# A change to a kernel

A Trainium2 kernel in raw Bass. Each change is traced through the code before it is run; then its result is given, and at the end why.

## The inputs

The reference program's inputs, by name, type and shape:

~~~text
x: float32 [32, 128, 128]
ctx_1024: float32 [32, 128, 128]
L0_attn_wq: float32 [16, 128, 8]
L0_attn_bq: float32 [16, 1, 8]
L0_attn_wk: float32 [16, 128, 8]
L0_attn_bk: float32 [16, 1, 8]
L0_attn_wv: float32 [16, 128, 8]
L0_attn_bv: float32 [16, 1, 8]
L0_attn_wo: float32 [128, 128]
L0_attn_bo: float32 [128]
L0_xattn_Wk: float32 [8, 8]
L0_xattn_Wq: float32 [8, 8]
L0_xattn_Wv: float32 [8, 8]
L0_xattn_Wo: float32 [128, 128]
L0_ffn_W1: float32 [512, 128]
L0_ffn_b1: float32 [512]
L0_ffn_W2: float32 [128, 512]
L0_ffn_b2: float32 [128]
~~~

## The kernel

This version passes the check below. Parts that the changes do not touch are left out, as marked.

~~~python
import struct
from contextlib import ExitStack
import concourse.bass as bass
from concourse import mybir
F32 = mybir.dt.float32
F16 = mybir.dt.float16
BF16 = mybir.dt.bfloat16
ALU = mybir.AluOpType
ACT = mybir.ActivationFunctionType
AXX = mybir.AxisListType.X
AX2 = mybir.AxisListType.XY
RMAX = bass.bass_isa.ReduceOp.max
B, S, D, H, E = 32, 128, 128, 16, 8
FF = 512
HALVES = 2
HH = H // HALVES
HQ = 4
PAIR = 2 * S
PAIRS = B // 2
SCALE = float(E) ** -0.5
EPS = 1e-5
NTERM = 3
GROUPS = 4
GROUPS_HALF = GROUPS // HALVES
GROUP_ROWS = 32
MAX_AT = GROUP_ROWS - 1
ROW_STEP = 4
MROW = 256.0
Q_PARTS = (0, 0, 1)
K_PARTS = (0, 1, 0)
MAGIC = 12582912.0
NAMES = ("sq", "sk", "cq", "ck")
NHC = FF // 128
CH = 1024
NCH = B * S // CH
NU = NCH * NHC
NG = B // 4
RNG, TOP, SC, INV, ZR, ZU, ZP, LO, HI, OUT, ROUT, EOUT = range(12)
INT_TOP = 32000.0
INVERSE_AT, X_SCALES, H_SCALES = 5, 11, 24
DVE_ALONE = (1, 3, 7, 11)
INT_ORDER = [u for c in range(NCH) for u in sorted(range(c * NHC, (c + 1) * NHC), key=lambda u: u not in DVE_ALONE)]
LEAD_PAIRS = 5
ORDER = [("S", i) for i in range(LEAD_PAIRS)]
for _i in range(PAIRS - LEAD_PAIRS):
    ORDER += [("C", _i), ("S", LEAD_PAIRS + _i)]
ORDER += [("C", _i) for _i in range(PAIRS - LEAD_PAIRS, PAIRS)]
RING = 4
LOADS = 2
TASKS = 2 * B
FIRST_SLOT, LAST_SLOT = -5, TASKS + 3
QK_AT, V_AT, CK_AT, FILL_AT, VC_AT, BIAS_AT = 5, 4, 5, 4, 3, -1
XT_AT, XN_AT, CT_AT, CN_AT = 7, 3, 8, 6
EXT_AT = [(4 * i, 4) for i in range(B // 4 - 1)] + [(B - 4, 2), (B - 2, 2)]
NEXT = len(EXT_AT)
EXT_SLOTS = {TASKS - 2: (0, 1), TASKS - 1: (2, 3), TASKS: (4, 5), TASKS + 1: (6,), TASKS + 2: (7,)}
class Task:
    def __init__(self, kind, m, pos):
        self.kind, self.m, self.pos = kind, m, pos
        self.pair, self.half = divmod(m, 2)
        self.ring = self.pair % RING
        self.par = pos % 2
    @property
    def q(self):
        return "sq" if self.kind == "S" else "cq"
    @property
    def k(self):
        return "sk" if self.kind == "S" else "ck"
SEQ = [Task(kind, 2 * i + half, 2 * at + half) for at, (kind, i) in enumerate(ORDER) for half in range(2)]
S_POS = {t.m: t.pos for t in SEQ if t.kind == "S"}
C_POS = {t.m: t.pos for t in SEQ if t.kind == "C"}
S_FIRST = {S_POS[2 * i]: i for i in range(PAIRS)}
C_FIRST = {C_POS[2 * i]: i for i in range(PAIRS)}
def task(k):
    return SEQ[k] if 0 <= k < TASKS else None
def tasks_to(k):
    return min(max(k + 1, 0), TASKS)
def s_to(k):
    return sum(p <= k for p in S_POS.values())
def over_slots(slot):
    for k in range(FIRST_SLOT, LAST_SLOT + 1):
        slot(k)
def decoder_layer(nc, xT, xN, cT, cN, wq, wk, wv, bq, bk, bv, woT_u, bo, Wk, Wq, Wv, woT_x,
                  w1T, b1, w2T, b2, out):
    with ExitStack() as ctx:
        def sb(name, shape, dt=F32):
            return ctx.enter_context(nc.sbuf_tensor(name, shape, dt))
        def sem(name):
            return ctx.enter_context(nc.semaphore(name))
        ident, ident_b = sb("ident", [128, 128]), sb("ident_b", [128, 128], BF16)
# ... lines 91 to 100 left out
        g_cross = sb("g_cross", [128, D])
        zero_col = sb("zero_col", [128, 1])
        eps_col, magic_col = sb("eps_col", [128, 1]), sb("magic_col", [128, 1])
        minus_half = sb("minus_half", [128, 1])
        w1_sb, w2_sb = sb("w1_sb", [128, FF]), sb("w2_sb", [128, FF])
        w1_q, w2_q = sb("w1_q", [128, FF], BF16), sb("w2_q", [128, FF], BF16)
        w_abs, w_abs_all = sb("w_abs", [128, 2]), sb("w_abs_all", [128, 2])
        w_scale, w_inv = sb("w_scale", [128, 2]), sb("w_inv", [128, 2])
        b1_sb, b2_wide = sb("b1_sb", [128, NHC]), sb("b2_wide", [128, D])
        arena_h = sb("arena_h", [128, NHC * B * S])
        arena_q = sb("arena_q", [128, NHC * B * S // 2])
        xT_in = [sb(f"xT_in{i}", [128, PAIR]) for i in range(LOADS)]
        cT_in = [sb(f"cT_in{i}", [128, PAIR]) for i in range(LOADS)]
# ... lines 114 to 118 left out
        parts = {n: sb(f"parts_{n}", [128, 2, PAIR], F16) for n in NAMES}
        words = HQ * PAIR // 2
        stack_words = {n: [arena_h[:, (RING * i + r) * words:(RING * i + r + 1) * words] for r in range(RING)]
                       for i, n in enumerate(NAMES)}
        stack = {n: [w.bitcast(F16).rearrange("r (a t) -> r a t", a=HQ) for w in stack_words[n]] for n in NAMES}
        x1_all = arena_q[:, 0:B * D].rearrange("p (b d) -> p b d", b=B)
        v_words = {"S": arena_q[:, B * D:2 * B * D], "C": arena_h[:, RING * 4 * words:RING * 4 * words + B * D]}
# ... lines 126 to 129 left out
        def v_places(words_, i, first, count):
            return words_.rearrange("p (b i j c) -> p b i j c", i=2, j=4, c=32)[:, :, i, :, first:first + count]
        def v_pair(kind, ring):
            return v_words[kind][:, 2 * ring * v_tile:2 * (ring + 1) * v_tile]
# ... lines 134 to 144 left out
        x2_ext = sb("x2_ext", [128, 2, NEXT])
        hT = arena_h[:, :].rearrange("p (c t) -> p c t", c=NHC)
        hq = arena_q[:, :].bitcast(BF16).rearrange("p (c t) -> p c t", c=NHC)
        xqT = sb("xqT", [128, B * S], BF16)
        x_magic = [sb(f"x_magic{i}", [128, CH]) for i in range(2)]
        x_int = [sb(f"x_int{i}", [128, CH], BF16) for i in range(2)]
        ext, ext_all = [sb(f"ext{i}", [128, 2]) for i in range(2)], [sb(f"ext_all{i}", [128, 2]) for i in range(2)]
        qs = [sb(f"quant{i}", [128, 12]) for i in range(2)]
        h_ext = sb("h_ext", [128, 2, NU])
        y_out = [sb(f"y_out{i}", [128, 4, D]) for i in range(4)]
        o_stats, o_mv = sb("o_stats", [128, 8, 6]), [sb(f"o_mv{i}", [128, 8, 2]) for i in range(2)]
        o_ln, o_raw = [sb(f"o_ln{i}", [128, 8]) for i in range(2)], [sb(f"o_raw{i}", [128, 8]) for i in range(2)]
        o_newt = [sb(f"o_newt{i}", [128, 4, 8]) for i in range(2)]
        ident_out = sb("ident_out", [128, 128])
        ps = ctx.enter_context(nc.psum_tensor("ps", [128, 8 * 512], F32))
        def bank(i, n=1):
            return ps[:, 512 * i:512 * (i + n)]
        ps_s1 = bank(0, 2)
        ps_s2 = bank(2, 2)
        ps_u = bank(4)
        ps_t = bank(5)
        ps_x = bank(6)
        ps_o = bank(7)
        ps_w = bank(2)
        w_q, w_k, w_v, w_b = sem("wq_landed"), sem("wk_landed"), sem("wv_landed"), sem("bq_bk_landed")
        w_out, w_cross, w_ffn = sem("w_out_landed"), sem("w_cross_landed"), sem("w_ffn_landed")
        s_xT = [sem(f"xT_landed{i}") for i in range(LOADS)]
        s_cT = [sem(f"cT_landed{i}") for i in range(LOADS)]
        s_xN = [sem(f"xN_landed{i}") for i in range(RING)]
        s_cN = [sem(f"cN_landed{i}") for i in range(LOADS)]
        s_stack = {n: [sem(f"stack_{n}{i}_landed") for i in range(RING)] for n in NAMES}
        s_maxrow = [sem(f"max_row_landed{i}") for i in range(2)]
        s_out = [sem(f"out_stored{i}") for i in range(4)]
        b_turned, b_ready = sem("bq_bk_turned"), sem("bq_bk_ready")
        wg_ready, cleared, c_cleared = sem("group_weights_ready"), sem("self_stacks_cleared"), sem("cross_stacks_cleared")
        masks, columns, v_ready = sem("masks_ready"), sem("columns_ready"), sem("v_tiles_ready")
        mask_step, v_zeroed = sem("mask_step"), sem("v_zeroed")
        blks, pe_setup, folded = sem("blocks_ready"), sem("setup_products_done"), sem("folded_weights_ready")
        w_ready, w_step, dve_step = sem("w_abs_ready"), sem("w_quant_step"), sem("dve_step")
        p1, p2, pv = sem("scores_done"), sem("shifted_done"), sem("pv_done")
        mt, tu, ta, oo, tx = (sem("max_turned"), sem("u_turned"), sem("att_turned"), sem("o_done"),
                              sem("x1_turned"))
        pqk, pvv, pck = sem("qk_projected"), sem("v_projected"), sem("ck_projected")
        mx, rs, an, yy, bs, ag = (sem("max_done"), sem("recip_done"), sem("att_done"), sem("y_done"),
                                  sem("stats_done"), sem("mean_var_done"))
        ve, rq, xn = sem("var_eps_done"), sem("rstd_done"), sem("x_new_done")
        ex, mte, ue, tae, txe = (sem("exp_done"), sem("max_rows_out"), sem("u_out"), sem("attT_out"),
                                 sem("cq_full_out"))
        eqk, evv, eck = sem("qk_full_out"), sem("v_out"), sem("ck_full_out")
        split_hi = {n: sem(f"split_hi_{n}") for n in NAMES}
        split_done = {n: sem(f"split_{n}") for n in NAMES}
        xb, vc, mm = sem("x_bias_done"), sem("v_ctx_done"), sem("min_max_done")
        f_ext, f_all = sem("extremes_done"), sem("extremes_shared")
        f_xm, f_xi, f_xt, f_xo = (sem("x_magic_done"), sem("x_int_done"), sem("x_int_turned"), sem("xqT_done"))
        f_h, f_g, f_mx = sem("ffn1_done"), sem("gelu_done"), sem("h_extreme_done")
        f_hm, f_hd, f_hi = sem("h_magic_act"), sem("h_magic_dve"), sem("h_int_done")
        f_b, f_id, f_y = sem("x2_bias_done"), sem("ident_out_done"), sem("ffn2_done")
        f_bs, f_ag, f_ln, f_rx, f_nw = (sem("o_stats_done"), sem("o_mean_var_done"), sem("o_ln_done"),
                                        sem("o_raw_done"), sem("o_newton_step"))
# ... lines 204 to 211 left out
        def by_group(tile):
            return tile.rearrange("p (e g a) -> p g e a", g=GROUPS, a=HQ)
        def in_groups(tile):
            return tile.rearrange("p (g e a) -> p g e a", g=GROUPS, a=HQ)
        def need(eng, semaphore, count):
            if count > 0:
                eng.wait_ge(semaphore, count)
        def landed(i, ring, each=16):
            return (i // ring + 1) * each
        def split(eng, name, full, i):
            hi, lo = parts[name][:, 0, :], parts[name][:, 1, :]
            if i > 0:
                eng.wait_ge(s_stack[name][(i - 1) % RING], landed(i - 1, RING, 16 * NTERM))
            eng.tensor_tensor(hi, full, zero_col[:, 0:1].broadcast_to([128, PAIR]), ALU.add).then_inc(split_hi[name], 1)
            eng.wait_ge(split_hi[name], i + 1)
            eng.tensor_tensor(lo, full, hi, ALU.subtract).then_inc(split_done[name], 1)
        @block.sync
        def _(sp):
# ... lines 230 to 247 left out
            def fill(name, which, i):
                sp.wait_ge(split_done[name], i + 1)
                for t, part in enumerate(which):
                    sp.dma_start(stack[name][i % RING][t::ROW_STEP, :, :],
                                 parts[name][:, part, :]).then_inc(s_stack[name][i % RING], 16)
            def ring_free(pos, i):
                if i >= RING:
                    sp.wait_ge(p2, 2 * pos[2 * (i - RING) + 1] + 2)
# ... lines 256 to 261 left out
            def setup_loads():
                for dst, src in ((bv_sb, bv), (wo_self, woT_u), (bo_wide, bo.partition_broadcast(128))):
                    sp.dma_start(dst[:, :], src).then_inc(w_out, 16)
                load_xN(0)
                sp.dma_start(wo_raw[:, :], woT_x).then_inc(w_cross, 16)
                for j, w in enumerate((Wk, Wq, Wv)):
                    sp.dma_start(small_w[:, j, :], w.unsqueeze(0).broadcast_to([H, E, E])).then_inc(w_cross, 16)
            def ffn_loads():
                sp.dma_start(w1_sb[:, :], w1T).then_inc(w_ffn, 16)
                sp.dma_start(w2_sb[:, :].rearrange("p (c n) -> p c n", c=NHC),
                             w2T.rearrange("(c p) n -> p c n", p=128)).then_inc(w_ffn, 16)
                sp.dma_start(b1_sb[:, :], b1).then_inc(w_ffn, 16)
                sp.dma_start(b2_wide[:, :], b2.partition_broadcast(128)).then_inc(w_ffn, 16)
            def slot(k):
                nxt = task(k + 1)
                self_fill, cross_fill = S_FIRST.get(k + FILL_AT), C_FIRST.get(k + FILL_AT)
                if self_fill is not None:
                    if self_fill < RING:
                        sp.wait_ge(cleared, 1 if self_fill == 0 else 2)
                    ring_free(S_POS, self_fill)
                    fill("sq", Q_PARTS, self_fill)
                    if self_fill == 0:
                        setup_loads()
                if cross_fill is not None:
                    if cross_fill < RING:
                        sp.wait_ge(c_cleared, 1)
                    ring_free(C_POS, cross_fill)
                    fill("ck", K_PARTS, cross_fill)
                if nxt is not None:
                    sp.wait_ge(mte, nxt.pos + 1)
                    sp.dma_start(stack[nxt.q][nxt.ring][MAX_AT::GROUP_ROWS, :, nxt.half * S:nxt.half * S + S],
                                 max_rows[nxt.par][:, :]).then_inc(s_maxrow[nxt.par], 16)
                if self_fill is not None and self_fill > 0:
                    fill("sk", K_PARTS, self_fill)
                if cross_fill is not None:
                    fill("cq", Q_PARTS, cross_fill)
                for at, first, load in ((XT_AT, S_FIRST, load_xT), (XN_AT, S_FIRST, load_xN),
                                        (CT_AT, C_FIRST, load_cT), (CN_AT, C_FIRST, load_cN)):
                    i = first.get(k + at)
                    if i is not None and not (load is load_xT and i < LOADS) and not (load is load_xN and i == 0):
                        load(i)
                if k == -2:
                    ffn_loads()
            over_slots(slot)
            for g in range(NG):
                if g < NG - 1:
                    sp.wait_ge(f_za, g + 1)
                else:
                    sp.wait_ge(f_zd, 1)
                sp.dma_start(out[4 * g:4 * g + 4].rearrange("b s d -> s b d"), y_out[g % 4][:, :, :]).then_inc(s_out[g % 4], 16)
            for i in range(4):
                sp.wait_ge(s_out[i], 16 * (NG // 4))
        @block.gpsimd
        def _(pool):
            pool.memset(one_cell[:, :], 1.0)
            pool.memset(zero_col[:, :], 0.0)
            pool.memset(eps_col[:, :], EPS)
            pool.memset(minus_half[:, :], -0.5)
            pool.memset(magic_col[:, :], MAGIC).then_inc(columns, 1)
            pool.memset(ident[:, :], 0.0)
            pool.memset(head_mask[:, :, :], 1.0).then_inc(mask_step, 1)
            pool.wait_ge(mask_step, 1)
# ... lines 324 to 328 left out
            pool.affine_select(out=head_mask[:, :, :], in_=head_mask[:, :, :], compare_op=ALU.is_ge, fill=0.0,
                               base=E - 1, pattern=[[E, H], [0, E]], channel_multiplier=-1).then_inc(masks, 1)
            def v_ones(words_):
                for i in range(2):
                    last = pool.memset(v_places(words_, i, 16 * i + E, E), 1.0)
                last.then_inc(v_ready, 1)
            pool.wait_ge(v_zeroed, 1)
            v_ones(v_pair("S", 0))
            rest = v_words["S"][:, 2 * v_tile:]
            pool.memset(rest, 0.0).then_inc(v_zeroed, 1)
            pool.wait_ge(v_zeroed, 2)
            v_ones(rest)
            def cross_setup():
                pool.memset(v_words["C"], 0.0).then_inc(v_zeroed, 1)
                pool.wait_ge(v_zeroed, 3)
                v_ones(v_words["C"])
                for name, value in (("ck", MROW), ("cq", 0.0)):
                    at = RING * NAMES.index(name) * words
                    last = pool.memset(arena_h[:, at:at + RING * words].bitcast(F16), value)
                last.then_inc(c_cleared, 1)
            def slot(k):
                v = task(k - 4)
                if v is not None:
                    pool.wait_ge(ag, v.pos + 1)
                    pool.tensor_tensor(var_eps[v.par][:, :], mean_var[v.par][:, 1:2], eps_col[:, :], ALU.add).then_inc(ve, 1)
                    pool.wait_ge(ve, v.pos + 1)
                    need(pool, xn, v.pos - 1)
                    pool.tensor_tensor(rstd[v.par][:, :], var_eps[v.par][:, :], minus_half[:, :], ALU.pow).then_inc(rq, 1)
                i = S_FIRST.get(k + FILL_AT)
                if i:
                    pool.wait_ge(eqk, 2 * i + 2)
                    split(pool, "sk", k_full[:, :], i)
                i = C_FIRST.get(k + FILL_AT)
                if i is not None:
                    pool.wait_ge(txe, 2 * i + 2)
                    split(pool, "cq", cq_full[i % RING][:, :], i)
                i = S_FIRST.get(k + BIAS_AT)
                if i is not None:
                    if i == 0:
                        pool.wait_ge(folded, 1)
                    pool.wait_ge(s_xN[i % RING], landed(i, RING))
                    if i >= RING:
                        pool.wait_ge(yy, S_POS[2 * (i - RING) + 1] + 1)
                    pool.tensor_tensor(x_bias[i % RING][:, :, :], xN_in[i % RING][:, :, :],
                                       bias_self[:, :].unsqueeze(1).broadcast_to([128, 2, D]), ALU.add).then_inc(xb, 1)
                i = C_FIRST.get(k + VC_AT)
                if i is not None:
                    pool.wait_ge(s_cN[i % LOADS], landed(i, LOADS))
                    if i >= RING:
                        pool.wait_ge(pv, 2 * C_POS[2 * (i - RING) + 1] + 2)
                    src = cN_in[i % LOADS][:, :, :].rearrange("p h (b i j e) -> p (h b) i j e", b=2, i=2, j=4)
                    for col in range(2):
                        dst = v_places(v_pair("C", i % RING), col, 16 * col, E)
                        last = pool.tensor_tensor(dst, src[:, :, col, :, :],
                                                  zero_col[:, 0:1].unsqueeze(2).unsqueeze(3).broadcast_to([128, 4, 4, E]),
                                                  ALU.add)
                    last.then_inc(vc, 1)
                i = S_FIRST.get(k + QK_AT)
                if i:
                    pool.wait_ge(eqk, 2 * i + 1)
                    split(pool, "sq", q_full[:, :], i)
                i = C_FIRST.get(k + CK_AT)
                if i is not None:
                    pool.wait_ge(eck, i + 1)
                    split(pool, "ck", ck_full[:, :], i)
                if k == 0:
                    pool.wait_ge(w_ready, 2)
                    pool.partition_all_reduce(w_abs_all[:, :], w_abs[:, :], 128, RMAX).then_inc(f_all, 1)
                if k == -1:
                    cross_setup()
            over_slots(slot)
            def x2_bias(c):
                t = x2_all[:, c * 8:(c + 1) * 8, :]
                pool.tensor_tensor(t, t, b2_wide[:, :].unsqueeze(1).broadcast_to([128, 8, D]),
                                   ALU.add).then_inc(f_b, 1)
            pool.wait_ge(f_ext, 2)
            pool.partition_all_reduce(ext_all[0][:, :], ext[0][:, :], 128, RMAX).then_inc(f_all, 1)
            for c in range(NCH):
                pool.wait_ge(f_xm, c + 1)
                x2_bias(c)
            pool.wait_ge(f_ext, 4)
            pool.partition_all_reduce(ext_all[1][:, :], ext[1][:, :], 128, RMAX).then_inc(f_all, 1)
        @block.scalar
        def _(act):
            act.dma_start(wq_sb[:, :], wq).then_inc(w_q, 16)
            act.dma_start(wk_sb[:, :], wk).then_inc(w_k, 16)
            act.preload_act_table_set("natural_log_exp_and_others")
            def slot(k):
# ... lines 417 to 421 left out
                if nxt is not None:
                    act.wait_ge(mt, nxt.pos + 1)
                    need(act, s_maxrow[nxt.par], 16 * (nxt.pos // 2))
                    act.mul(max_rows[nxt.par][:, :], ps_x[0:H, S:2 * S], 1.0 / MROW).then_inc(mte, 1)
                i = S_FIRST.get(k + QK_AT)
                if i is not None:
# ... lines 428 to 430 left out
                    for j, (full, name) in enumerate(((q_full, "sq"), (k_full, "sk"))):
                        need(act, split_done[name], i)
                        act.activation(full[:, :], ps_o[:, j * PAIR:(j + 1) * PAIR], ACT.Identity,
                                       bias=bqk_sb[:, j:j + 1]).then_inc(eqk, 1)
                i = S_FIRST.get(k + V_AT)
                if i is not None:
                    if i == 0:
                        act.wait_ge(split_done["sk"], 1)
                        act.wait_ge(cleared, 1)
                        for t, part in enumerate(K_PARTS):
                            act.dma_start(stack["sk"][0][t::ROW_STEP, :, :],
                                          parts["sk"][:, part, :]).then_inc(s_stack["sk"][0], 16)
                    act.wait_ge(v_ready, 1 if i == 0 else 2)
                    act.wait_ge(pvv, i + 1)
                    if i >= RING:
                        act.wait_ge(pv, 2 * S_POS[2 * (i - RING) + 1] + 2)
                    src = ps_o[:, 0:2 * D].rearrange("p (b i j e) -> p b i j e", b=4, i=2, j=4)
                    for col in range(2):
                        last = act.copy(v_places(v_pair("S", i % RING), col, 16 * col, E), src[:, :, col, :, :])
                    last.then_inc(evv, 1)
                i = C_FIRST.get(k + CK_AT)
                if i is not None:
                    act.wait_ge(pck, i + 1)
                    need(act, split_done["ck"], i)
                    act.copy(ck_full[:, :], ps_o[:, 0:PAIR]).then_inc(eck, 1)
                if a is not None:
                    act.wait_ge(p2, 2 * a.pos + 1)
# ... lines 458 to 508 left out
            def o_norm(c):
                n = o_newt[c % 2]
                act.wait_ge(f_nw, 4 * (c + 1))
                for i in range(2 if c < NCH - 1 else 1):
                    g = 2 * c + i
                    if g >= 4:
                        act.wait_ge(s_out[g % 4], 16 * (g // 4))
                    for b in range(4):
                        last = act.activation(out_order(y_out[g % 4][:, b, :]),
                                              bank(g)[:, b * D:(b + 1) * D].rearrange("p (e h) -> p e h", h=H), ACT.Identity,
                                              bias=n[:, 3, 4 * i + b:4 * i + b + 1], scale=n[:, 2, 4 * i + b:4 * i + b + 1])
                    last.then_inc(f_za, 1)
# ... lines 521 to 526 left out
                    o_norm(0)
            for c in range(1, NCH):
                o_rstd(c)
                o_norm(c)
        @block.vector
        def _(dve):
            mrow_pair = struct.unpack("<f", struct.pack("<HH", 0x5C00, 0x5C00))[0]
            dve.memset(stack_words["sk"][0], mrow_pair)
            dve.memset(stack_words["sq"][0], 0.0).then_inc(cleared, 1)
            dve.memset(v_pair("S", 0), 0.0).then_inc(v_zeroed, 1)
            for landed_, w, src in ((w_q, wq_g, wq_sb), (w_k, wk_g, wk_sb)):
                dve.wait_ge(landed_, 16)
                dve.tensor_copy(in_groups(w[:, :]), by_group(src[:, :])).then_inc(wg_ready, 1)
            def pair_0():
                dve.wait_ge(b_turned, 1)
                dve.tensor_copy(bqk_sb[:, :], ps_t[:, 0:2]).then_inc(b_ready, 1)
                dve.wait_ge(columns, 1)
                for i, (name, full) in enumerate((("sq", q_full), ("sk", k_full))):
                    dve.wait_ge(eqk, i + 1)
                    split(dve, name, full[:, :], 0)
                dve.memset(arena_h[:, RING * words + words:2 * RING * words], mrow_pair)
                dve.memset(arena_h[:, words:RING * words], 0.0).then_inc(cleared, 1)
                dve.wait_ge(masks, 1)
                dve.tensor_copy(ident_b[:, :], ident[:, :])
            def blocks():
                dve.wait_ge(w_cross, 16 * 4)
                for j, blk in ((0, blk_k), (1, blk_q)):
# ... lines 554 to 563 left out
            def folded_weights():
                dve.wait_ge(pe_setup, 1)
                dve.tensor_tensor(bias_self[:, :], ps_t[:, 0:D], bo_wide[:, :], ALU.add)
                dve.tensor_copy(g_cross[:, :], ps_t[:, D:2 * D])
                dve.tensor_copy(wo_cross[:, :], ps_t[:, 2 * D:3 * D]).then_inc(folded, 1)
            def weight_extremes():
                dve.wait_ge(w_ffn, 16 * 4)
                for j, w in enumerate((w1_sb, w2_sb)):
                    dve.tensor_reduce(w_abs[:, j:j + 1], w[:, :], AXX, ALU.max, apply_absolute_value=True).then_inc(w_ready, 1)
            quantised = [0]
            def own_step(ins):
                quantised[0] += 1
                ins.then_inc(w_step, 1)
                dve.wait_ge(w_step, quantised[0])
            def quantise_weights():
                dve.wait_ge(f_all, 1)
                own_step(dve.tensor_scalar(w_scale[:, :], w_abs_all[:, :], 1.0 / 127.0, 1e-8, ALU.mult, ALU.max))
                own_step(dve.reciprocal(w_inv[:, :], w_scale[:, :]))
                for j, (w, q) in enumerate(((w1_sb, w1_q), (w2_sb, w2_q))):
                    own_step(dve.tensor_scalar(w[:, :], w[:, :], w_inv[:, j:j + 1], MAGIC, ALU.mult, ALU.add))
                    own_step(dve.tensor_scalar(w[:, :], w[:, :], MAGIC - 127.0, MAGIC + 127.0, ALU.max, ALU.min))
                    own_step(dve.tensor_scalar(q[:, :], w[:, :], -MAGIC, None, ALU.add))
            def x2_extremes(i):
                first, count = EXT_AT[i]
                rows = x2_all[:, first:first + count, :]
                dve.wait_ge(xn, C_POS[first + count - 1] + 1)
                dve.tensor_reduce(x2_ext[:, 0, i:i + 1], rows, AX2, ALU.max).then_inc(mm, 1)
                dve.tensor_reduce(x2_ext[:, 1, i:i + 1], rows, AX2, ALU.min, negate=True).then_inc(mm, 1)
            def slot(k):
                b, w, x, v = task(k + 2), task(k - 2), task(k - 3), task(k - 4)
                def maximum(half):
                    if b is None:
                        return
                    dve.wait_ge(p1, 2 * b.pos + (half + 1))
                    if half == 0:
                        need(dve, mt, b.pos - 1)
                    dve.tensor_reduce(neg_max[b.par][:, HH * half:HH * half + HH],
                                      ps_s1.rearrange("p (h k) -> p h k", h=HH), AXX, ALU.max,
                                      negate=True).then_inc(mx, 1)
                if k == -5:
                    pair_0()
                maximum(0)
                if w is not None:
                    u = ps_t[:, 0:2 * S].rearrange("p (h c) -> p h c", c=16)
                    dve.wait_ge(tu, w.pos + 1)
                    dve.reciprocal(r_sum[:, :], u[:, :, E]).then_inc(rs, 1)
                if v is not None:
                    dve.wait_ge(rq, v.pos + 1)
                    if v.kind == "S":
                        dst, src = in_groups(x1_all[:, v.m, :]), by_group(y_sb[v.par][:, :])
                    else:
                        dst, src = x2_all[:, v.m, :], y_sb[v.par][:, :]
                    dve.tensor_scalar(dst, src, mean_var[v.par][:, 0:1], rstd[v.par][:, :],
                                      ALU.subtract, ALU.mult).then_inc(xn, 1)
                if w is not None:
                    dve.wait_ge(rs, w.pos + 1)
                    need(dve, ta, w.pos)
                    dve.tensor_tensor(att[:, :, :], u[:, :, 0:E], r_sum[:, :].unsqueeze(2).broadcast_to([128, H, E]),
                                      ALU.mult).then_inc(an, 1)
                if k == 1:
                    folded_weights()
                    weight_extremes()
                maximum(1)
                if x is not None:
                    dve.wait_ge(oo, x.pos + 1)
                    if x.kind == "S":
                        dve.wait_ge(xb, x.pair + 1)
                        dst, own, residual = y_sb[x.par][:, :], ps_o[:, 0:D], x_bias[x.ring][:, x.half, :]
                    else:
                        dve.wait_ge(xn, S_POS[x.m] + 1)
                        dst, own, residual = (by_group(y_sb[x.par][:, :]), by_group(ps_o[:, 0:D]),
                                              in_groups(x1_all[:, x.m, :]))
                    dve.tensor_tensor(dst, own, residual, ALU.add).then_inc(yy, 1)
                    dve.wait_ge(yy, x.pos + 1)
                    dve.bn_stats(stats[:, :], y_sb[x.par][:, :]).then_inc(bs, 1)
                    dve.wait_ge(bs, x.pos + 1)
                    dve.bn_aggr(mean_var[x.par][:, :], stats[:, :]).then_inc(ag, 1)
                if k == -1:
                    blocks()
                if k == 3:
                    quantise_weights()
                for i in EXT_SLOTS.get(k, ()):
                    x2_extremes(i)
            over_slots(slot)
            step = [0]
            def own(ins):
                step[0] += 1
                ins.then_inc(dve_step, 1)
                dve.wait_ge(dve_step, step[0])
            def scales(i):
                q, e = qs[i], ext_all[i]
                c = lambda n: q[:, n:n + 1]
                own(dve.tensor_tensor(c(RNG), e[:, 0:1], e[:, 1:2], ALU.add))
                own(dve.tensor_tensor(c(TOP), e[:, 0:1], e[:, 1:2], ALU.max))
                own(dve.tensor_scalar(c(SC), c(RNG), 1.0 / 255.0, 1e-8, ALU.mult, ALU.max))
                own(dve.scalar_tensor_tensor(out=c(TOP), in0=c(TOP), scalar=1.0 / INT_TOP, in1=c(SC), op0=ALU.mult, op1=ALU.max))
                own(dve.reciprocal(c(INV), c(TOP)))
                own(dve.tensor_scalar(c(ZR), e[:, 1:2], c(INV), MAGIC, ALU.mult, ALU.add))
                own(dve.tensor_scalar(c(ZU), c(ZR), -MAGIC, -128.0, ALU.add, ALU.add))
                own(dve.tensor_scalar(c(ZP), c(ZU), -128.0, 127.0, ALU.max, ALU.min))
                own(dve.tensor_scalar(c(LO), c(ZP), -1.0, -128.0, ALU.mult, ALU.add))
                own(dve.tensor_scalar(c(HI), c(ZP), -1.0, 127.0, ALU.mult, ALU.add))
                own(dve.tensor_tensor(c(OUT), c(SC), w_scale[:, i:i + 1], ALU.mult))
            x2_extremes(NEXT - 1)
            dve.wait_ge(mm, 2 * NEXT)
            dve.tensor_reduce(ext[0][:, :], x2_ext[:, :, :], AXX, ALU.max).then_inc(f_ext, 2)
            dve.wait_ge(f_all, 2)
            scales(0)
            assert step[0] == X_SCALES
            def x_ints(c):
                dve.wait_ge(f_xm, c + 1)
                if c >= 2:
                    dve.wait_ge(f_xt, c - 1)
                dve.tensor_scalar(x_int[c % 2][:, :], low_words(x_magic[c % 2][:, :]), qs[0][:, LO:LO + 1],
                                  qs[0][:, HI:HI + 1], ALU.max, ALU.min).then_inc(f_xi, 1)
            x_ints(0)
            x_ints(1)
            for u in range(NU):
                c, hc = divmod(u, NHC)
                h = hT[:, hc, c * CH:(c + 1) * CH]
                dve.wait_ge(f_g, u + 1)
                dve.tensor_reduce(h_ext[:, 0, u:u + 1], h, AXX, ALU.max).then_inc(f_mx, 1)
                dve.tensor_reduce(h_ext[:, 1, u:u + 1], h, AXX, ALU.min, negate=True).then_inc(f_mx, 1)
                if hc == 0 and c + 2 < NCH:
                    x_ints(c + 2)
            dve.wait_ge(f_mx, 2 * NU)
            dve.tensor_reduce(ext[1][:, :], h_ext[:, :, :], AXX, ALU.max).then_inc(f_ext, 2)
            dve.wait_ge(f_all, 3)
            scales(1)
            def out_scales():
                q = qs[1]
                own(dve.reciprocal(q[:, ROUT:ROUT + 1], q[:, OUT:OUT + 1]))
                own(dve.tensor_scalar(q[:, EOUT:EOUT + 1], q[:, ROUT:ROUT + 1], q[:, ROUT:ROUT + 1], EPS, ALU.mult, ALU.mult))
                dve.tensor_scalar(ident_out[:, :], ident[:, :], q[:, ROUT:ROUT + 1], None, ALU.mult).then_inc(f_id, 1)
            def h_ints(u):
                c, hc = divmod(u, NHC)
                h = hT[:, hc, c * CH:(c + 1) * CH]
                if u in DVE_ALONE:
                    dve.tensor_scalar(h, h, qs[1][:, INV:INV + 1], MAGIC, ALU.mult, ALU.add).then_inc(f_hd, 1)
                    dve.wait_ge(f_hd, DVE_ALONE.index(u) + 1)
                else:
                    dve.wait_ge(f_hm, magic_before(u) + 1)
                dve.tensor_scalar(hq[:, hc, c * CH:(c + 1) * CH], low_words(h), qs[1][:, LO:LO + 1], qs[1][:, HI:HI + 1],
                                  ALU.max, ALU.min).then_inc(f_hi, 1)
            def o_sums(c):
                for i in range(2):
# ... lines 710 to 762 left out
        def _(pe):
# ... lines 764 to 777 left out
            def slot(k):
# ... lines 779 to 832 left out
                if nxt is not None:
# ... lines 834 to 837 left out
                    need(pe, txe, s_to(k - 5))
                    pe.transpose(ps_x[0:H, S:2 * S], neg_max[nxt.par][:, :], ident[:, :]).then_inc(mt, 1)
                if w is not None:
                    pe.wait_ge(ue, w.pos + 1)
                    need(pe, an, w.pos)
                    if w.pos == 0:
                        pe.wait_ge(folded, 1)
                    for blk in range(2):
                        last = pe.transpose(ps_t[:, blk * S:(blk + 1) * S], u_sb[:, blk * S:(blk + 1) * S], ident[:, :])
                    last.then_inc(tu, 1)
                qk, vv, ck = S_FIRST.get(k + QK_AT), S_FIRST.get(k + V_AT), C_FIRST.get(k + CK_AT)
                if qk is not None or vv is not None or ck is not None:
                    need(pe, yy, tasks_to(k - 4))
                if qk is not None:
# ... lines 852 to 876 left out
                if x is not None:
# ... lines 878 to 883 left out
                    pe.matmul(ps_o[:, 0:D], attT[:, :], (wo_self if x.kind == "S" else wo_cross)[:, :],
                              start=True, stop=True, skip_group_check=True).then_inc(oo, 1)
                if w is not None:
                    pe.wait_ge(an, w.pos + 1)
                    need(pe, mte, tasks_to(k + 1))
                    need(pe, tae, tasks_to(k - 3))
                    need(pe, txe, s_to(k - 5))
                    pe.transpose(ps_x[:, 0:S], att[:, :, :].rearrange("p h e -> p (h e)"), ident[:, :]).then_inc(ta, 1)
                if v is not None and v.kind == "S":
                    pe.wait_ge(xn, v.pos + 1)
                    pe.transpose(ps_x[:, 2 * S:3 * S], x1_all[:, v.m, :], ident[:, :]).then_inc(tx, 1)
            over_slots(slot)
            def turn_x(c):
                pe.wait_ge(f_xi, c + 1)
                if c >= 2:
                    pe.wait_ge(f_xo, c - 1)
                for b in range(8):
                    last = pe.transpose(bank(c % 2).bitcast(BF16)[:, b * S:(b + 1) * S],
                                        x_int[c % 2][:, b * S:(b + 1) * S], ident_b[:, :])
                last.then_inc(f_xt, 1)
            turn_x(0)
            turn_x(1)
            for u in range(NU):
                c, hc = divmod(u, NHC)
                pe.wait_ge(f_xo, c + 1)
                if u >= 3:
                    pe.wait_ge(f_g, u - 2)
                for i in range(2):
                    last = pe.matmul(bank(2 + 2 * (u % 3) + i), w1_q[:, hc * 128:(hc + 1) * 128],
                                     xqT[:, c * CH + i * 512:c * CH + (i + 1) * 512], start=True, stop=True)
                last.then_inc(f_h, 1)
                if hc == 1 and 1 <= c < NCH - 1:
                    turn_x(c + 1)
            def residual(g):
                pe.wait_ge(f_b, g // 2 + 1)
                pe.matmul(bank(g), ident_out[:, :], x2_all[:, 4 * g:4 * g + 4, :].rearrange("p b d -> p (b d)"),
                          start=True, stop=False, skip_group_check=True)
            pe.wait_ge(f_id, 1)
            pe.wait_ge(f_g, NU)
            residual(0)
            residual(1)
# ... lines 925 to 936 left out
def kernel(**inputs):
# ... lines 938 to 970 left out
    args = [nc.dram_tensor(n, v.shape, _mybir.dt.from_np(v.dtype), kind="ExternalInput").ap()
            for n, v in arrays.items()]
    out = nc.dram_tensor("out_dram", (B, S, D), _mybir.dt.float32, kind="ExternalOutput").ap()
# ... lines 974 to 977 left out
~~~

## The check

Each version is built for the chip and then run in the instruction-level simulator with its race detector on. The run must end, and the outputs must be finite and agree with the reference within bounds. A version can fail by a data race, a semaphore race, a deadlock, NaN or inf, wrong values, a read of memory that it has not written, or a refusal by the build. The simulator fills memory that was never written with NaN and refuses most reads of bytes that still belong to an earlier tile. The race detector takes semaphore waits and drains, with what follows from them, as order. Queue order serves between TensorE's matmuls and transposes, except in the row-tile case below; on another engine it does not order a compute instruction's write after an earlier compute instruction's read, whatever the distance. It also counts as data races, when nothing orders them, two engines on one PSUM bank and 32-partition quadrant, reads included; two matmuls from different row tiles of one tiling mode into one bank and quadrant; and two Pool instructions in which different Q7 cores both read or both write the same 16 partitions, the cores being counted from each operand's start partition. A wait on an engine's compute instruction covers its earlier compute instructions. Most reads of SBUF or PSUM bytes last written under another tensor's name are refused, padding included.

## Change 1, to the kernel above

~~~diff
--- before.py
+++ after.py
@@ -26,6 +26,7 @@
 MAX_AT = GROUP_ROWS - 1
 ROW_STEP = 4
 MROW = 256.0
+MROW_PAIR = struct.unpack("<f", struct.pack("<HH", 0x5C00, 0x5C00))[0]
 Q_PARTS = (0, 0, 1)
 K_PARTS = (0, 1, 0)
 MAGIC = 12582912.0
@@ -37,7 +38,7 @@
 NG = B // 4
 RNG, TOP, SC, INV, ZR, ZU, ZP, LO, HI, OUT, ROUT, EOUT = range(12)
 INT_TOP = 32000.0
-INVERSE_AT, X_SCALES, H_SCALES = 5, 11, 24
+INVERSE_AT, X_SCALES, H_SCALES = 6, 12, 26
 DVE_ALONE = (1, 3, 7, 11)
 INT_ORDER = [u for c in range(NCH) for u in sorted(range(c * NHC, (c + 1) * NHC), key=lambda u: u not in DVE_ALONE)]
 LEAD_PAIRS = 5
@@ -51,6 +52,7 @@
 FIRST_SLOT, LAST_SLOT = -5, TASKS + 3
 QK_AT, V_AT, CK_AT, FILL_AT, VC_AT, BIAS_AT = 5, 4, 5, 4, 3, -1
 XT_AT, XN_AT, CT_AT, CN_AT = 7, 3, 8, 6
+CROSS_RING_AT = (1, 3, 5, 7)
 EXT_AT = [(4 * i, 4) for i in range(B // 4 - 1)] + [(B - 4, 2), (B - 2, 2)]
 NEXT = len(EXT_AT)
 EXT_SLOTS = {TASKS - 2: (0, 1), TASKS - 1: (2, 3), TASKS: (4, 5), TASKS + 1: (6,), TASKS + 2: (7,)}
@@ -104,7 +106,8 @@
         minus_half = sb("minus_half", [128, 1])
         w1_sb, w2_sb = sb("w1_sb", [128, FF]), sb("w2_sb", [128, FF])
         w1_q, w2_q = sb("w1_q", [128, FF], BF16), sb("w2_q", [128, FF], BF16)
-        w_abs, w_abs_all = sb("w_abs", [128, 2]), sb("w_abs_all", [128, 2])
+        w_abs, ones_2 = sb("w_abs", [128, 2]), sb("ones_2", [2, 128])
+        w_top, w_top_diag = sb("w_top", [2, 1]), sb("w_top_diag", [2, 2])
         w_scale, w_inv = sb("w_scale", [128, 2]), sb("w_inv", [128, 2])
         b1_sb, b2_wide = sb("b1_sb", [128, NHC]), sb("b2_wide", [128, D])
         arena_h = sb("arena_h", [128, NHC * B * S])
@@ -148,7 +151,8 @@
         xqT = sb("xqT", [128, B * S], BF16)
         x_magic = [sb(f"x_magic{i}", [128, CH]) for i in range(2)]
         x_int = [sb(f"x_int{i}", [128, CH], BF16) for i in range(2)]
-        ext, ext_all = [sb(f"ext{i}", [128, 2]) for i in range(2)], [sb(f"ext_all{i}", [128, 2]) for i in range(2)]
+        ext = [sb(f"ext{i}", [128, 2]) for i in range(2)]
+        top, top_diag = [sb(f"top{i}", [2, 1]) for i in range(2)], [sb(f"top_diag{i}", [2, 2]) for i in range(2)]
         qs = [sb(f"quant{i}", [128, 12]) for i in range(2)]
         h_ext = sb("h_ext", [128, 2, NU])
         y_out = [sb(f"y_out{i}", [128, 4, D]) for i in range(4)]
@@ -165,7 +169,7 @@
         ps_t = bank(5)
         ps_x = bank(6)
         ps_o = bank(7)
-        ps_w = bank(2)
+        ps_ext = bank(7)
         w_q, w_k, w_v, w_b = sem("wq_landed"), sem("wk_landed"), sem("wv_landed"), sem("bq_bk_landed")
         w_out, w_cross, w_ffn = sem("w_out_landed"), sem("w_cross_landed"), sem("w_ffn_landed")
         s_xT = [sem(f"xT_landed{i}") for i in range(LOADS)]
@@ -194,7 +198,9 @@
         split_hi = {n: sem(f"split_hi_{n}") for n in NAMES}
         split_done = {n: sem(f"split_{n}") for n in NAMES}
         xb, vc, mm = sem("x_bias_done"), sem("v_ctx_done"), sem("min_max_done")
-        f_ext, f_all = sem("extremes_done"), sem("extremes_shared")
+        f_ext, f_et, f_top, f_all = (sem("extremes_done"), sem("extremes_turned"), sem("extremes_diagonal"),
+                                     sem("extremes_shared"))
+        w_turned, w_diag, w_shared = sem("w_abs_turned"), sem("w_abs_diagonal"), sem("w_abs_shared")
         f_xm, f_xi, f_xt, f_xo = (sem("x_magic_done"), sem("x_int_done"), sem("x_int_turned"), sem("xqT_done"))
         f_h, f_g, f_mx = sem("ffn1_done"), sem("gelu_done"), sem("h_extreme_done")
         f_hm, f_hd, f_hi = sem("h_magic_act"), sem("h_magic_dve"), sem("h_int_done")
@@ -284,7 +290,7 @@
                         setup_loads()
                 if cross_fill is not None:
                     if cross_fill < RING:
-                        sp.wait_ge(c_cleared, 1)
+                        sp.wait_ge(c_cleared, cross_fill + 1)
                     ring_free(C_POS, cross_fill)
                     fill("ck", K_PARTS, cross_fill)
                 if nxt is not None:
@@ -314,6 +320,7 @@
         @block.gpsimd
         def _(pool):
             pool.memset(one_cell[:, :], 1.0)
+            pool.memset(ones_2[:, :], 1.0)
             pool.memset(zero_col[:, :], 0.0)
             pool.memset(eps_col[:, :], EPS)
             pool.memset(minus_half[:, :], -0.5)
@@ -332,20 +339,16 @@
                 for i in range(2):
                     last = pool.memset(v_places(words_, i, 16 * i + E, E), 1.0)
                 last.then_inc(v_ready, 1)
-            pool.wait_ge(v_zeroed, 1)
-            v_ones(v_pair("S", 0))
             rest = v_words["S"][:, 2 * v_tile:]
             pool.memset(rest, 0.0).then_inc(v_zeroed, 1)
             pool.wait_ge(v_zeroed, 2)
             v_ones(rest)
-            def cross_setup():
-                pool.memset(v_words["C"], 0.0).then_inc(v_zeroed, 1)
-                pool.wait_ge(v_zeroed, 3)
-                v_ones(v_words["C"])
-                for name, value in (("ck", MROW), ("cq", 0.0)):
-                    at = RING * NAMES.index(name) * words
-                    last = pool.memset(arena_h[:, at:at + RING * words].bitcast(F16), value)
-                last.then_inc(c_cleared, 1)
+            def cross_ring(r):
+                pool.memset(v_pair("C", r), 0.0).then_inc(v_zeroed, 1)
+                pool.memset(stack_words["ck"][r], MROW_PAIR)
+                pool.memset(stack_words["cq"][r], 0.0).then_inc(c_cleared, 1)
+                pool.wait_ge(v_zeroed, 3 + r)
+                v_ones(v_pair("C", r))
             def slot(k):
                 v = task(k - 4)
                 if v is not None:
@@ -391,23 +394,16 @@
                 if i is not None:
                     pool.wait_ge(eck, i + 1)
                     split(pool, "ck", ck_full[:, :], i)
-                if k == 0:
-                    pool.wait_ge(w_ready, 2)
-                    pool.partition_all_reduce(w_abs_all[:, :], w_abs[:, :], 128, RMAX).then_inc(f_all, 1)
-                if k == -1:
-                    cross_setup()
+                if k in CROSS_RING_AT:
+                    cross_ring(CROSS_RING_AT.index(k))
             over_slots(slot)
             def x2_bias(c):
                 t = x2_all[:, c * 8:(c + 1) * 8, :]
                 pool.tensor_tensor(t, t, b2_wide[:, :].unsqueeze(1).broadcast_to([128, 8, D]),
                                    ALU.add).then_inc(f_b, 1)
-            pool.wait_ge(f_ext, 2)
-            pool.partition_all_reduce(ext_all[0][:, :], ext[0][:, :], 128, RMAX).then_inc(f_all, 1)
             for c in range(NCH):
                 pool.wait_ge(f_xm, c + 1)
                 x2_bias(c)
-            pool.wait_ge(f_ext, 4)
-            pool.partition_all_reduce(ext_all[1][:, :], ext[1][:, :], 128, RMAX).then_inc(f_all, 1)
         @block.scalar
         def _(act):
             act.dma_start(wq_sb[:, :], wq).then_inc(w_q, 16)
@@ -434,13 +430,7 @@
                                        bias=bqk_sb[:, j:j + 1]).then_inc(eqk, 1)
                 i = S_FIRST.get(k + V_AT)
                 if i is not None:
-                    if i == 0:
-                        act.wait_ge(split_done["sk"], 1)
-                        act.wait_ge(cleared, 1)
-                        for t, part in enumerate(K_PARTS):
-                            act.dma_start(stack["sk"][0][t::ROW_STEP, :, :],
-                                          parts["sk"][:, part, :]).then_inc(s_stack["sk"][0], 16)
-                    act.wait_ge(v_ready, 1 if i == 0 else 2)
+                    act.wait_ge(v_ready, 2 if i == 0 else 3)
                     act.wait_ge(pvv, i + 1)
                     if i >= RING:
                         act.wait_ge(pv, 2 * S_POS[2 * (i - RING) + 1] + 2)
@@ -448,6 +438,12 @@
                     for col in range(2):
                         last = act.copy(v_places(v_pair("S", i % RING), col, 16 * col, E), src[:, :, col, :, :])
                     last.then_inc(evv, 1)
+                    if i == 0:
+                        act.wait_ge(split_done["sk"], 1)
+                        act.wait_ge(cleared, 1)
+                        for t, part in enumerate(K_PARTS):
+                            act.dma_start(stack["sk"][0][t::ROW_STEP, :, :],
+                                          parts["sk"][:, part, :]).then_inc(s_stack["sk"][0], 16)
                 i = C_FIRST.get(k + CK_AT)
                 if i is not None:
                     act.wait_ge(pck, i + 1)
@@ -530,10 +526,12 @@
                 o_norm(c)
         @block.vector
         def _(dve):
-            mrow_pair = struct.unpack("<f", struct.pack("<HH", 0x5C00, 0x5C00))[0]
-            dve.memset(stack_words["sk"][0], mrow_pair)
+            dve.memset(stack_words["sk"][0], MROW_PAIR)
             dve.memset(stack_words["sq"][0], 0.0).then_inc(cleared, 1)
             dve.memset(v_pair("S", 0), 0.0).then_inc(v_zeroed, 1)
+            dve.wait_ge(v_zeroed, 1)
+            for i in range(2):
+                dve.memset(v_places(v_pair("S", 0), i, 16 * i + E, E), 1.0).then_inc(v_ready, 1)
             for landed_, w, src in ((w_q, wq_g, wq_sb), (w_k, wk_g, wk_sb)):
                 dve.wait_ge(landed_, 16)
                 dve.tensor_copy(in_groups(w[:, :]), by_group(src[:, :])).then_inc(wg_ready, 1)
@@ -544,7 +542,7 @@
                 for i, (name, full) in enumerate((("sq", q_full), ("sk", k_full))):
                     dve.wait_ge(eqk, i + 1)
                     split(dve, name, full[:, :], 0)
-                dve.memset(arena_h[:, RING * words + words:2 * RING * words], mrow_pair)
+                dve.memset(arena_h[:, RING * words + words:2 * RING * words], MROW_PAIR)
                 dve.memset(arena_h[:, words:RING * words], 0.0).then_inc(cleared, 1)
                 dve.wait_ge(masks, 1)
                 dve.tensor_copy(ident_b[:, :], ident[:, :])
@@ -575,9 +573,14 @@
                 quantised[0] += 1
                 ins.then_inc(w_step, 1)
                 dve.wait_ge(w_step, quantised[0])
+            def weight_top():
+                dve.wait_ge(w_turned, 1)
+                own_step(dve.tensor_reduce(w_top[:, :], ps_t[0:2, 2 * S:3 * S], AXX, ALU.max))
+                dve.tensor_scalar(w_top_diag[:, :], ident[0:2, 0:2], w_top[:, 0:1], None, ALU.mult).then_inc(w_diag, 1)
+            def weight_scale():
+                dve.wait_ge(w_shared, 1)
+                own_step(dve.tensor_scalar(w_scale[:, :], ps_t[:, 3 * S:3 * S + 2], 1.0 / 127.0, 1e-8, ALU.mult, ALU.max))
             def quantise_weights():
-                dve.wait_ge(f_all, 1)
-                own_step(dve.tensor_scalar(w_scale[:, :], w_abs_all[:, :], 1.0 / 127.0, 1e-8, ALU.mult, ALU.max))
                 own_step(dve.reciprocal(w_inv[:, :], w_scale[:, :]))
                 for j, (w, q) in enumerate(((w1_sb, w1_q), (w2_sb, w2_q))):
                     own_step(dve.tensor_scalar(w[:, :], w[:, :], w_inv[:, j:j + 1], MAGIC, ALU.mult, ALU.add))
@@ -622,8 +625,13 @@
                                       ALU.mult).then_inc(an, 1)
                 if k == 1:
                     folded_weights()
+                if k == 2:
+                    weight_top()
+                maximum(1)
+                if k == 1:
                     weight_extremes()
-                maximum(1)
+                if k == 2:
+                    weight_scale()
                 if x is not None:
                     dve.wait_ge(oo, x.pos + 1)
                     if x.kind == "S":
@@ -650,11 +658,16 @@
                 step[0] += 1
                 ins.then_inc(dve_step, 1)
                 dve.wait_ge(dve_step, step[0])
+            def shared_extremes(i):
+                dve.wait_ge(f_et, i + 1)
+                own(dve.tensor_reduce(top[i][:, :], ps_ext[0:2, 0:128], AXX, ALU.max))
+                dve.tensor_scalar(top_diag[i][:, :], ident[0:2, 0:2], top[i][:, 0:1], None, ALU.mult).then_inc(f_top, 1)
+                dve.wait_ge(f_all, i + 1)
             def scales(i):
-                q, e = qs[i], ext_all[i]
+                q, e = qs[i], ps_ext[:, 128:130]
                 c = lambda n: q[:, n:n + 1]
-                own(dve.tensor_tensor(c(RNG), e[:, 0:1], e[:, 1:2], ALU.add))
-                own(dve.tensor_tensor(c(TOP), e[:, 0:1], e[:, 1:2], ALU.max))
+                own(dve.tensor_scalar(c(RNG), e[:, 0:1], e[:, 1:2], None, ALU.add))
+                own(dve.tensor_scalar(c(TOP), e[:, 0:1], e[:, 1:2], None, ALU.max))
                 own(dve.tensor_scalar(c(SC), c(RNG), 1.0 / 255.0, 1e-8, ALU.mult, ALU.max))
                 own(dve.scalar_tensor_tensor(out=c(TOP), in0=c(TOP), scalar=1.0 / INT_TOP, in1=c(SC), op0=ALU.mult, op1=ALU.max))
                 own(dve.reciprocal(c(INV), c(TOP)))
@@ -666,8 +679,8 @@
                 own(dve.tensor_tensor(c(OUT), c(SC), w_scale[:, i:i + 1], ALU.mult))
             x2_extremes(NEXT - 1)
             dve.wait_ge(mm, 2 * NEXT)
-            dve.tensor_reduce(ext[0][:, :], x2_ext[:, :, :], AXX, ALU.max).then_inc(f_ext, 2)
-            dve.wait_ge(f_all, 2)
+            dve.tensor_reduce(ext[0][:, :], x2_ext[:, :, :], AXX, ALU.max).then_inc(f_ext, 1)
+            shared_extremes(0)
             scales(0)
             assert step[0] == X_SCALES
             def x_ints(c):
@@ -687,8 +700,8 @@
                 if hc == 0 and c + 2 < NCH:
                     x_ints(c + 2)
             dve.wait_ge(f_mx, 2 * NU)
-            dve.tensor_reduce(ext[1][:, :], h_ext[:, :, :], AXX, ALU.max).then_inc(f_ext, 2)
-            dve.wait_ge(f_all, 3)
+            dve.tensor_reduce(ext[1][:, :], h_ext[:, :, :], AXX, ALU.max).then_inc(f_ext, 1)
+            shared_extremes(1)
             scales(1)
             def out_scales():
                 q = qs[1]
@@ -842,6 +855,10 @@
                     need(pe, an, w.pos)
                     if w.pos == 0:
                         pe.wait_ge(folded, 1)
+                        pe.wait_ge(w_ready, 2)
+                        pe.transpose(ps_t[0:2, 2 * S:3 * S], w_abs[:, :], ident[:, :]).then_inc(w_turned, 1)
+                    if w.pos == 1:
+                        pe.wait_ge(w_step, 2)
                     for blk in range(2):
                         last = pe.transpose(ps_t[:, blk * S:(blk + 1) * S], u_sb[:, blk * S:(blk + 1) * S], ident[:, :])
                     last.then_inc(tu, 1)
@@ -889,6 +906,10 @@
                     need(pe, tae, tasks_to(k - 3))
                     need(pe, txe, s_to(k - 5))
                     pe.transpose(ps_x[:, 0:S], att[:, :, :].rearrange("p h e -> p (h e)"), ident[:, :]).then_inc(ta, 1)
+                    if w.pos == 0:
+                        pe.wait_ge(w_diag, 1)
+                        pe.matmul(ps_t[:, 3 * S:3 * S + 2], ones_2[:, :], w_top_diag[:, :], start=True, stop=True,
+                                  skip_group_check=True).then_inc(w_shared, 1)
                 if v is not None and v.kind == "S":
                     pe.wait_ge(xn, v.pos + 1)
                     pe.transpose(ps_x[:, 2 * S:3 * S], x1_all[:, v.m, :], ident[:, :]).then_inc(tx, 1)
@@ -901,6 +922,13 @@
                     last = pe.transpose(bank(c % 2).bitcast(BF16)[:, b * S:(b + 1) * S],
                                         x_int[c % 2][:, b * S:(b + 1) * S], ident_b[:, :])
                 last.then_inc(f_xt, 1)
+            def share_extremes(i):
+                pe.wait_ge(f_ext, i + 1)
+                pe.transpose(ps_ext[0:2, 0:128], ext[i][:, :], ident[:, :]).then_inc(f_et, 1)
+                pe.wait_ge(f_top, i + 1)
+                pe.matmul(ps_ext[:, 128:130], ones_2[:, :], top_diag[i][:, :], start=True, stop=True,
+                          skip_group_check=True).then_inc(f_all, 1)
+            share_extremes(0)
             turn_x(0)
             turn_x(1)
             for u in range(NU):
@@ -914,6 +942,8 @@
                 last.then_inc(f_h, 1)
                 if hc == 1 and 1 <= c < NCH - 1:
                     turn_x(c + 1)
+            pe.wait_ge(f_g, NU)
+            share_extremes(1)
             def residual(g):
                 pe.wait_ge(f_b, g // 2 + 1)
                 pe.matmul(bank(g), ident_out[:, :], x2_all[:, 4 * g:4 * g + 4, :].rearrange("p b d -> p (b d)"),
~~~

### Trace

1. The diff, in order.
 - Constants: `INVERSE_AT, X_SCALES, H_SCALES` become 6, 12, 26; `MROW_PAIR` and `CROSS_RING_AT` are added.
 - Tiles: `ones_2`, `w_top`, `w_top_diag`, `top`, `top_diag` replace `w_abs_all` and `ext_all`. `ps_ext` is bank 7.
 - Semaphores: `f_et`, `f_top`, `w_turned`, `w_diag`, `w_shared`.
 - sync: waits `c_cleared` for `cross_fill + 1`.
 - gpsimd: `ones_2` memset; `wait_ge(v_zeroed, 1)` and `v_ones(v_pair("S", 0))` removed; `cross_ring(r)` at k = 1, 3, 5, 7; all-reduces removed.
 - scalar: `v_ready` thresholds 2 and 3; the first `sk` fill moves after the v copy.
 - vector: zeroes pair 0, waits `v_zeroed` 1, writes the ones with two `v_ready` increments; `weight_top`, `weight_scale`, `shared_extremes`; scales read PSUM.
 - tensor: small transposes and matmuls into `ps_t` and `ps_ext`, with waits.

2. Step counts. `shared_extremes(0)` has one `own`, and `scales(0)` has eleven: RNG, TOP, SC, TOP, INV, ZR, ZU, ZP, LO, HI, OUT. The total is 12, so the assert holds. INV is step 1 + 5 = 6. The second round brings 24, and two `own` calls in `out_scales` give 26. All three constants agree.

3. Cross rings. `ORDER` puts C0 at index 5, so `C_FIRST` is {10:0, 14:1, 18:2, 22:3, ...}. With `FILL_AT` 4 the fills come at k = 6, 10, 14, 18. The rings are cleared at Pool's k = 1, 3, 5, 7, and sync waits for 1, 2, 3, 4. `c_cleared` is on the `cq` memset, and the `ck` memset is earlier on the same engine, so the wait covers both. The first context-v write is at k = 7 (`VC_AT` 3), after ring 0's `v_zeroed` wait of 3. The value of `v_tile` is not printed; the rings together cover what `RING` pairs use.

4. Is each `v_zeroed` wait met by only one set of increments? Before the change, DVE's memset of pair 0 gave 1, Pool waited for 1, then zeroed `rest` and gave 2; ring C followed as 3. The increments were chained. Now Pool runs:
 `pool.memset(rest, 0.0).then_inc(v_zeroed, 1)` with no wait on DVE before it. Its printed earlier wait is `pool.wait_ge(mask_step, 1)`, a semaphore Pool increments itself; lines 324 to 328 are left out. DVE runs:
 `dve.memset(v_pair("S", 0), 0.0).then_inc(v_zeroed, 1)` then `dve.wait_ge(v_zeroed, 1)`.
 Both increments start from 0. If Pool's lands first, the value is 1 and DVE's wait passes with its own memset still in flight. If DVE's lands first, the wait means what was intended. Two different increments can meet one wait, and Pool's increment is ordered neither before nor after that wait. The removed `pool.wait_ge(v_zeroed, 1)` was the line that ordered them.

5. Does anything else hold Pool's memset after DVE's wait? DVE's first instructions signal only `cleared` and `v_zeroed`; no printed Pool line before `rest` waits for either. Engines are independent streams that synchronise through semaphores, as the Trainium skill's overview page of the architecture says, so nothing printed closes the question. Pool probably takes longer to arrive, with several memsets and selects, but duration is not order.

6. `v_ready` has the same form. DVE adds one for each of two ones-memsets; Pool's `v_ones(rest)` adds one after `v_zeroed` reaches 2. ACT waits for 2 when i = 0. The value 2 can be DVE first + DVE second, or DVE first + Pool. In the second case the ones of column 1 in pair 0 may not be written when the value reaches 2. Pool's `v_zeroed` wait of 2 needs DVE's zeroing, but not DVE's ones. For i > 0 the threshold 3 takes all three, and the ring increments come after Pool's `rest`; Pool's k = 1 is far behind the i = 0 work, and DVE's own two are ordered before the ring increments through `folded`, for which Pool waits in that slot. So the second wait is ambiguous too, unless ACT's earlier waits already cover both of DVE's increments.

7. Weight extremes on the tensor queue. At w.pos 0 (k = 2) PE waits `folded` and `w_ready` 2, then transposes to `ps_t[0:2, 256:384]`. DVE's `weight_extremes` is in slot 1, so no cycle arises. DVE reaches `weight_top` after `att`, with `w_turned` already issued before `tu`. PE's matmul waits `w_diag`, DVE's `weight_scale` waits `w_shared`, and PE's next `ps_t` transpose at w.pos 1 waits `w_step` 2: top is 1, scale is 2. That keeps bank 5 apart for these two engines. Does `maximum(1)` between them block? It needs `p1` for task 4; the score lines are left out, but DVE's `w_diag` is issued before it, which keeps PE free to proceed.

8. Operand legality. The matmul contracts K = 2: `ones_2` [2,128] with the [2,2] diagonal gives [128,2]. `ident[0:2, 0:2]` times the pointer scalar is a diagonal. `scales` takes a PSUM tensor with a PSUM pointer scalar; the Trainium skill's PSUM page excludes pointer scalars from the single-PSUM-input limit. `ones_2` is written before `columns` is signalled, on which DVE waits, and PE follows DVE's later signals.

9. Bank 7. `share_extremes(0)` follows `f_ext` 1, after DVE's last `ps_o` read. FFN unit 2 writes banks 6 and 7, but PE gets to it through `f_xo`, hence `f_xt` and `f_xi`, which DVE issues only after `scales(0)`. The second sharing waits `f_g` NU; `residual` waits `f_id`, after `scales(1)`. `f_all` now counts 1 and 2, both from PE. Any use of it in unprinted lines cannot be judged.

10. Moved `sk` fill. ACT still waits `split_done["sk"]` and `cleared`; the v copy now comes first and depends on `pvv`, a projection. PE's order there is partly left out, but `pair_0` on DVE does not depend on this fill.

11. Ranking. The `v_zeroed` wait at DVE's head is earliest in the run and exists on every schedule as an unordered increment and wait; the `v_ready` wait of 2 is the second suspect. A data race on the ones columns would follow from the first, later. Numbers would probably come out right under simulator timing, so the detector is what should catch it. The forecast is a semaphore race on `v_zeroed`, or on `v_ready` if unseen Pool lines close the first.

Verdict before the run: it fails with a semaphore race (chance of passing: 7 in 100).

### Result

The version failed with a semaphore race.

~~~text
SemaphoreRace: DVE (I-2806) waits for semaphore $148 v_zeroed >= 1, which can be met by DVE (I-2804) (incremented it to 1) and also by Pool (I-633) (incremented it to 2): on hardware the wait may pass after either.
~~~

## Trying a fix

Step 4 found it: the message's I-2804 is DVE's zeroing of pair 0, I-2806 DVE's wait for 1, I-633 Pool's memset of `rest`. Step 6's `v_ready` wait for 2 is also on a semaphore that both engines raise. One Pool wait for `v_ready` 2 before `rest` orders both.

~~~diff
--- before.py
+++ after.py
@@ -340,4 +340,5 @@
                     last = pool.memset(v_places(words_, i, 16 * i + E, E), 1.0)
                 last.then_inc(v_ready, 1)
+            pool.wait_ge(v_ready, 2)
             rest = v_words["S"][:, 2 * v_tile:]
             pool.memset(rest, 0.0).then_inc(v_zeroed, 1)
~~~

DVE signals `v_ready` only after its `v_zeroed` wait, so Pool's `v_zeroed` increment now follows that wait. Pool's `v_ready` increment follows both of DVE's, so ACT's wait for 2 is safe. Counts stay 2, 3 and 3 + r. DVE needs nothing from Pool before its ones, so no cycle arises. The remaining risk is a second fault in the new bank 5 or bank 7 work, against unprinted lines; passing is more likely. Chance of passing: 82 in 100.

The patched version passed the check.

The run confirms that one wait, `pool.wait_ge(v_ready, 2)`, leaves no race that the check reports; the patched version was not run on a chip. It cures the fault, because each doubtful wait now has its intended increments first. It gives up the overlap of Pool's zeroing of `rest` with DVE's three memsets of pair 0. Its effect on `v_ready` was not tested alone, since no run had reported that wait.

## Why change 1 failed

The deciding rule comes from the check and the message: an increment that a wait does not count must not be able to meet it in place of one that it counts. Such an increment is safe when it is ordered after the wait, or after the increments that the wait counted; it races only when it is ordered after neither. Before the change Pool waited for DVE's increment ahead of its own, and DVE did not wait on the semaphore.

Harm on a chip is unclear. An early pass would let DVE's ones memset start without its guard behind DVE's own zero memset. The Trainium skill shows stale same-engine reads after writes on VectorE, which is not the case of two writes. No chip was run.

The trace in hindsight. Step 4 decided it, and it holds. The result settles step 5's doubt about lines 324 to 328: nothing unseen ordered Pool's increment after DVE's wait. Step 6's second suspect was not reported; the message names one race only, so the result neither confirms nor refutes it. The patched version orders Pool's `v_ready` increment after both of DVE's, so it does not have that ambiguity. DVE's `wg_ready` increments come after both ones memsets, so a projection that waits for them would put those memsets before ACT's wait. Whether ACT's waits on projections shielded the ones columns in this way rests on left-out lines. Steps 7, 9 and 10 rested partly on left-out lines; the patched version keeps those parts and passes, which supports them for the simulator only.

To carry over. When a change moves work to another engine and deletes a wait on a shared counter, list every increment of that counter and check that the deleted wait was not what ordered two engines' increments. Recheck each threshold, including waits newly added on the other engine.
